# A change to a kernel

A Trainium2 kernel in raw Bass. Each change is traced through the code before it is run; then its result is given, and at the end why.

## The inputs

From the reference program:

~~~python
kernel_name = 'mk_recurrent_d4_jaxref_r8_d4bd1c'
~~~

The reference program's inputs, by name, type and shape:

~~~text
L0_attn_x: float32 [8, 512, 128]
L0_attn_w_attn: float32 [384, 128]
L0_attn_w_proj: float32 [128, 128]
L0_ffn_gate_w: float32 [16, 128]
L0_ffn_expert_bias: float32 [16]
L0_ffn_w_gate: float32 [16, 128, 128]
L0_ffn_w_up: float32 [16, 128, 128]
L0_ffn_w_down: float32 [16, 128, 128]
L0_ffn_shared_gate_w: float32 [128, 128]
L0_ffn_shared_up_w: float32 [128, 128]
L0_ffn_shared_down_w: float32 [128, 128]
L1_attn_qkv_w: float32 [128, 384]
L1_attn_qkv_b: float32 [384]
L1_attn_out_w: float32 [128, 128]
L1_attn_out_b: float32 [128]
L1_ffn_Wg: float32 [8, 128]
L1_ffn_W1: float32 [8, 128, 512]
L1_ffn_W2: float32 [8, 512, 128]
L2_attn_Wq: float32 [128, 128]
L2_attn_Wk: float32 [128, 128]
L2_attn_Wv: float32 [128, 128]
L2_attn_Wo: float32 [128, 128]
L2_attn_bo: float32 [128]
L2_ffn_W_fc: float32 [512, 128]
L2_ffn_ln_w: float32 [512]
L2_ffn_ln_b: float32 [512]
L2_ffn_W_proj: float32 [128, 512]
L3_attn_Wq: float32 [128, 128]
L3_attn_bq: float32 [128]
L3_attn_Wk: float32 [128, 128]
L3_attn_bk: float32 [128]
L3_attn_Wv: float32 [128, 128]
L3_attn_bv: float32 [128]
L3_attn_Wo: float32 [128, 128]
L3_attn_bo: float32 [128]
L3_ffn_router_w: float32 [8, 128]
L3_ffn_w1: float32 [8, 512, 128]
L3_ffn_b1: float32 [8, 512]
L3_ffn_w2: float32 [8, 128, 512]
L3_ffn_b2: float32 [8, 128]
~~~

## The kernel

This version passes the check below. Parts that the changes do not touch are left out, as marked.

~~~python
from contextlib import ExitStack
import numpy as np
import concourse.bass as bass
from concourse import mybir
F32 = mybir.dt.float32
F32R = mybir.dt.float32r
BF16 = mybir.dt.bfloat16
ALU = mybir.AluOpType
ACT = mybir.ActivationFunctionType
AX = mybir.AxisListType
P = 128
D = 128
B, T = 8, 512
NB = T // P
H, HD = 16, 8
# ... lines 16 to 30 left out
        self.sem, self.per = sems.new(name), per
    def now(self, b, n):
        return (b + 1) * self.per + n
# ... lines 34 to 48 left out
    for i in range(NB):
        dve.tensor_scalar(m["xn"][:, i, :], block_of(m["x"], k, i), m["mean_var"][:, i, 0:1],
                          m["rstd"][:, i:i + 1], ALU.subtract, ALU.mult).then_inc(s["xn"].sem, 1)
def prep_gpsimd(pool, s, m, k):
    pool.wait_ge(s["mean_var"].sem, s["mean_var"].now(k, NB))
    pool.sem_inc(m["passed"], 1)
    pool.tensor_scalar(m["var_eps"][:, :], m["mean_var"][:, :, 1], LN_EPS, 1.0, ALU.add,
                       ALU.mult).then_inc(s["var_eps"].sem, 1)
    pool.wait_ge(s["var_eps"].sem, s["var_eps"].now(k, 1))
    pool.tensor_tensor(m["rstd"][:, :], m["var_eps"][:, :], m["minus_half"][:, :],
                       ALU.pow).then_inc(s["rstd"].sem, 1)
def prep_tensor(pe, s, m, k, bank):
    pe.wait_ge(s["xn"].sem, s["xn"].now(k, NB))
# ... lines 62 to 74 stand in the diff
    m["stats"] = sb("stats", [P, NB, 6], F32)
    m["mean_var"] = sb("mean_var", [P, NB, 2], F32)
    m["var_eps"] = sb("var_eps", [P, NB], F32)
    m["rstd"] = sb("rstd", [P, NB], F32)
    m["xn"] = sb("xn", [P, NB, D], F32)
    m["xnT"] = sb("xnT", [P, T], F32)
    m["xnT_hi"] = sb("xnT_hi", [P, T], F32R)
    m["xnT_lo"] = sb("xnT_lo", [P, T], F32R)
def product3(pe, out, w_hi, w_lo, m):
    pe.matmul(out, w_hi, m["xnT_hi"][:, :], start=True, stop=False)
    pe.matmul(out, w_lo, m["xnT_hi"][:, :], start=False, stop=False)
    return pe.matmul(out, w_hi, m["xnT_lo"][:, :], start=False, stop=True)
def split_gpsimd(pool, done, hi, lo, stage, n0):
# ... lines 88 to 90 left out
E8, FC = 8, 4
# ... lines 92 to 97 left out
def softmax_layer(nc, layer, g, d):
    power_law = layer == 3
    with ExitStack() as ctx:
# ... lines 101 to 105 left out
        NPIECE = E8 * FC * P // 512
        wup_hi = sb("wup_hi", [P, E8 * FC * P], F32R)
        wup_lo = sb("wup_lo", [P, E8 * FC * P], F32R)
        wdn = sb("wdn", [P, E8, FC, D], F32)
        wqk_hi = sb("wqk_hi", [P, 2, 4, P], F32R)
        wqk_lo = sb("wqk_lo", [P, 2, 4, P], F32R)
        wv = sb("wv", [P, D], F32)
# ... lines 113 to 117 left out
        b1 = sb("b1", [P, E8, FC], F32)
# ... lines 119 to 150 left out
        NH = len(range(E8 * FC))
        s = signals(sems, layer, **PREP, qk_ps=8, qk_hi=8, qk_lo=8, qm=16, v_ps=1,
# ... lines 153 to 156 left out
                    up=NH, hid=NH, dn=NH, y_mul=E8, y=E8 - 1, gate=1, upd=1, updT=1, x_new=1)
# ... lines 158 to 164 left out
        w_down = sems.new(f"w_down_{layer}")
        block = ctx.enter_context(nc.Block())
        bank = g["bank"]
        QK_SPLITS = 4
        small = [(wv, d["wv"]), (wo, d["wo"]), (wr, d["wr"]), (bqk, d["bqk"]), (bv, d["bv"]),
# ... lines 170 to 173 left out
        N_SPLIT = QK_SPLITS + NPIECE
        N_PIECES = N_SPLIT + E8 * P // 512
        def piece(n):
            if n < QK_SPLITS:
# ... lines 178 to 180 left out
            if n < N_SPLIT:
                c = slice((n - QK_SPLITS) * 512, (n - QK_SPLITS + 1) * 512)
                return wup_hi[:, c], wup_lo[:, c], d["wup"][:, c]
            c = slice((n - N_SPLIT) * 512, (n - N_SPLIT + 1) * 512)
            return select[:, :, :].rearrange("k e p -> k (e p)")[:, c], None, d["select"][:, c]
        def staged(n):
            src = piece(n)[2]
            return stage[n % len(stage)][0:src.shape[0], 0:src.shape[1]]
        @block.sync
        def _(sync):
            for x in s.values():
                sync.sem_inc(x.sem, x.per)
            for tile, src in small:
                sync.dma_start(tile[:], src).then_inc(w_small, 16)
            for n in range(N_PIECES):
# ... lines 196 to 203 stand in the diff
            prep_gpsimd(pool, s, m, 0)
            fills = [(k4[96:P, :, :].bitcast(F32), 1.0), (qm[96:P, :, :].bitcast(F32), 0.0),
                     (neg_max[:, :, :], 0.0), (c_t[:, :].bitcast(F32), 0.0), (lg[:, :, :], -3e38),
                     (two[:, :, :], -3e38), (probs[:, :, 896:1024], 0.0),
                     (vs[:, :, :, :, :].bitcast(F32), 0.0)]
            for par in range(2):
                for j in range(4):
                    c = 64 * (1 - par) + 16 * j
                    fills.append((vs[:, par, :, j, c:c + 16].bitcast(F32), 1.0))
            pool.wait_ge(s["rstd"].sem, s["rstd"].now(0, 1))
            for n, (tile, value) in enumerate(fills):
                if n:
                    pool.wait_ge(setup, n)
                pool.memset(tile, value).then_inc(setup, 1)
            with pool.Fori(0, B) as b:
                def masked(h):
                    gr = h // 4
                    pool.wait_ge(s["qk_lo"].sem, s["qk_lo"].now(b, 2 * gr + 1))
# ... lines 222 to 241 left out
                for gr in range(4):
                    for h in range(4 * gr, 4 * gr + 4):
                        masked_max(h)
                    for h in range(4 * gr + 7, 4 * gr + 11):
                        if 8 <= h < H:
                            pool.wait_ge(s["qm_max"].sem, s["qm_max"].now(b, 4 * gr + 4))
                            masked(h)
                pool.wait_ge(s["qm_max"].sem, s["qm_max"].now(b, 16))
                prep_gpsimd(pool, s, m, b + 1)
                pool.wait_ge(s["gate"].sem, s["gate"].now(b, 1))
                pool.wait_ge(s["updT"].sem, s["updT"].before(b, 1))
                pool.tensor_tensor(upd[:, :], gate[:, :], s_t[:, :], ALU.mult)\
                    .then_inc(s["upd"].sem, 1)
# ... lines 255 to 261 stand in the diff
            act.wait_ge(w_small, N_SMALL)
            act.wait_ge(w_lo, N_SPLIT)
            act.wait_ge(setup, SETUP)
            with act.Fori(0, B) as b:
                act.preload_act_table_set(EXP_LN)
                for n in range(8):
                    a, gr = n % 2, n // 2
                    act.wait_ge(s["qk_ps"].sem, s["qk_ps"].now(b, n + 1))
                    if n == 0:
                        act.wait_ge(s["qm"].sem, s["qm"].before(b, 16))
                        act.wait_ge(s["s_ps"].sem, s["s_ps"].before(b, 48))
                    out = (k4 if a else q4)[0:96, gr, :]
                    act.activation(out, bank[3 + n % 4][0:96, :], ACT.Identity,
                                   bias=bqk[0:96, a, gr:gr + 1]).then_inc(s["qk_hi"].sem, 1)
                def router_exp():
                    act.wait_ge(s["route"].sem, s["route"].now(b, 12))
                    act.activation(lg_exp[:, :, :], lg_rel[:, :, :], ACT.Exp)\
                        .then_inc(s["lg_exp"].sem, 1)
                def max_to_sbuf(gr):
                    act.wait_ge(s["maxT"].sem, s["maxT"].now(b, gr + 1))
                    act.activation(q4[96:112, gr, :], bank[5][96:112, :], ACT.Copy)\
                        .then_inc(s["max_t"].sem, 1)
                def exps(h):
# ... lines 285 to 293 left out
                    for k, (lo, end) in enumerate(HALVES):
# ... lines 295 to 300 left out
                        act.activation(p_hi[:, h % 2, lo:end], probs[:, h % 2, lo:end], ACT.Copy)\
                            .then_inc(s["p_hi"].sem, 1)
                def denominator(gr):
                    rows = slice(64, 128) if gr % 2 == 0 else slice(0, 64)
                    act.wait_ge(s["pv"].sem, s["pv"].now(b, 4 * gr + 4))
                    if gr >= 2:
                        act.wait_ge(s["o_t"].sem, s["o_t"].now(b, gr - 1))
                    else:
                        act.wait_ge(s["o_t"].sem, s["o_t"].before(b, gr + 3))
                    act.activation(den_inv[rows, :], bank[6 + gr % 2][rows, :], ACT.Ln)\
                        .then_inc(s["den_ln"].sem, 1)
                    act.wait_ge(s["den_ln"].sem, s["den_ln"].now(b, gr + 1))
# ... lines 313 to 321 stand in the diff
                        denominator(h // 4 - 1)
                denominator(3)
                def hidden(n):
                    e, f = n // FC, n % FC
                    act.wait_ge(s["up"].sem, s["up"].now(b, n + 1))
                    if n >= 3:
                        act.wait_ge(s["dn"].sem, s["dn"].now(b, n - 2))
                    else:
                        act.wait_ge(s["dn"].sem, s["dn"].before(b, NH - 2 + n))
                    act.activation(hid[:, n % 3, :], bank[n % 3][:, :],
                                   ACT.Gelu if power_law else ACT.Silu,
                                   bias=b1[:, e, f:f + 1] if power_law else 0.0)\
                        .then_inc(s["hid"].sem, 1)
                hidden(0)
                hidden(1)
                act.wait_ge(s["s_ps_out"].sem, s["s_ps_out"].now(b, 1))
                act.wait_ge(s["upd"].sem, s["upd"].before(b, 1))
                act.activation(s_t[:, :], bank[6][:, :], ACT.Identity, bias=bo[:, 0:1])\
                    .then_inc(s["s_t"].sem, 1)
                act.wait_ge(s["cT_ps"].sem, s["cT_ps"].now(b, 1))
                act.wait_ge(s["c_ps"].sem, s["c_ps"].before(b, E8))
# ... lines 343 to 348 stand in the diff
                    if e:
                        act.wait_ge(s["y_mul"].sem, s["y_mul"].now(b, e))
# ... lines 351 to 363 stand in the diff
                dve.wait_ge(w_hi, n + 1)
                hi, lo, _ = piece(n)
                dve.tensor_tensor(lo, staged(n), hi.bitcast(F32), ALU.subtract).then_inc(w_lo, 1)
            dve.wait_ge(w_hi, N_PIECES)
            with dve.Fori(0, B) as b:
                def values():
                    dve.wait_ge(s["v_ps"].sem, s["v_ps"].now(b, 1))
                    dve.wait_ge(s["vs"].sem, s["vs"].before(b, 8))
                    dve.tensor_tensor(v_f[:, :, :],
                                      bank[7][:, :].rearrange("p (i e) -> p i e", i=NB),
                                      bv[:, :].unsqueeze(1).to_broadcast([P, NB, D]), ALU.add)\
                        .then_inc(s["v_f"].sem, 1)
                def group_values(gr):
                    dve.wait_ge(s["v_f"].sem, s["v_f"].now(b, 1))
                    if gr >= 2:
                        dve.wait_ge(s["pv"].sem, s["pv"].now(b, 4 * (gr - 1)))
                    else:
                        dve.wait_ge(s["pv"].sem, s["pv"].before(b, 4 * (gr + 3)))
                    par = gr % 2
                    v = v_f[:, :, 32 * gr:32 * gr + 32].rearrange("p i (j e) -> p i j e", j=4)
                    def part(at):
                        t0 = vs[:, par, 0, 0, 64 * par + at:64 * par + at + HD]
                        return bass.AP(tensor=t0.tensor, offset=t0.offset,
                                       ap=[t0.ap[0], [4 * P, NB], [P + 16, 4], [1, HD]])
                    dve.tensor_copy(part(0), v).then_inc(s["vs"].sem, 1)
                    dve.wait_ge(s["vs"].sem, s["vs"].now(b, 2 * gr + 1))
                    dve.tensor_tensor(part(HD), v, part(0).bitcast(F32), ALU.subtract)\
                        .then_inc(s["vs"].sem, 1)
                def route(n):
                    dve.wait_ge(s["route"].sem, s["route"].now(b, n))
                def route_top():
                    dve.wait_ge(s["lg_ps"].sem, s["lg_ps"].now(b, 1))
                    dve.tensor_copy(lg[:, :, 0:E8],
                                    bank[7][:, 0:NB * E8].rearrange("p (i e) -> p i e", i=NB))\
                        .then_inc(s["route"].sem, 1)
                    route(1)
                    dve.sem_inc(m["passed"], 1)
                    for i in range(NB):
                        dve.max(top[:, i, :], lg[:, i, :]).then_inc(s["route"].sem, 1)
                    route(5)
                    dve.tensor_copy(two[:, :, 0:2], top[:, :, 0:2]).then_inc(s["route"].sem, 1)
                    route(6)
                    dve.sem_inc(m["passed"], 1)
                    for i in range(NB):
                        dve.match_replace(rest[:, i, :], two[:, i, :], lg[:, i, :], 3e38)\
                            .then_inc(s["route"].sem, 1)
                    route(10)
                    dve.tensor_tensor(chosen[:, :, :], rest[:, :, 0:E8], lg[:, :, 0:E8],
                                      ALU.not_equal).then_inc(s["route"].sem, 1)
                    dve.tensor_tensor(lg_rel[:, :, :], lg[:, :, 0:E8],
                                      top[:, :, 0:1].to_broadcast([P, NB, E8]), ALU.subtract)\
                        .then_inc(s["route"].sem, 1)
                def route_rest():
                    dve.wait_ge(s["lg_exp"].sem, s["lg_exp"].now(b, 1))
                    dve.tensor_tensor(c_raw[:, :, :], lg_exp[:, :, :], chosen[:, :, :], ALU.mult)\
                        .then_inc(s["route"].sem, 1)
                    route(13)
                    dve.tensor_reduce(c_sum[:, :], c_raw[:, :, :], AX.X, ALU.add)\
                        .then_inc(s["route"].sem, 1)
                    route(14)
                    dve.reciprocal(c_inv[:, :], c_sum[:, :]).then_inc(s["route"].sem, 1)
                    route(15)
                    dve.wait_ge(s["cT_ps"].sem, s["cT_ps"].before(b, 1))
                    dve.tensor_tensor(c_tok[:, :, :], c_raw[:, :, :],
                                      c_inv[:, :].unsqueeze(2).to_broadcast([P, NB, E8]),
                                      ALU.mult).then_inc(s["route"].sem, 1)
                for n in range(8):
                    a, gr = n % 2, n // 2
                    rows = slice(64, 96) if a == 0 else slice(32, 64)
                    tile = (k4 if a else q4)[:, gr, :]
                    dve.wait_ge(s["qk_hi"].sem, s["qk_hi"].now(b, n + 1))
                    dve.scalar_tensor_tensor(out=tile[rows, :], in0=bank[3 + n % 4][rows, :],
                                             scalar=bqk[rows, a, gr:gr + 1],
                                             in1=tile[rows, :].bitcast(F32), op0=ALU.add,
# ... lines 438 to 446 stand in the diff
                            dve.wait_ge(s["maxT"].sem, s["maxT"].now(b, h // 4))
                        else:
                            dve.wait_ge(s["maxT"].sem, s["maxT"].before(b, 4))
                    for k, i in enumerate(reversed(range(NB))):
                        bk, lo, n = MAX_AT[i]
                        ready = 4 * h + (k + 1 if k < 2 else 4)
                        dve.wait_ge(s["max_ps"].sem, s["max_ps"].now(b, ready))
                        dve.tensor_reduce(neg_max[:, i, 96 + h:97 + h], bank[bk][:, lo:lo + n],
                                          AX.X, ALU.max, negate=True)\
                            .then_inc(s["neg_max"].sem, 1)
                def normalise(gr):
                    num = slice(64, 128) if gr % 2 else slice(0, 64)
                    den = slice(0, 64) if gr % 2 else slice(64, 128)
                    dve.wait_ge(s["den_inv"].sem, s["den_inv"].now(b, gr + 1))
                    if gr == 0:
                        dve.wait_ge(s["s_ps_out"].sem, s["s_ps_out"].before(b, 1))
                    dve.tensor_tensor(o_t[num, gr // 2, :], bank[6 + gr % 2][num, :],
                                      den_inv[den, :], ALU.mult).then_inc(s["o_t"].sem, 1)
                def lower(h):
                    for k, (lo, end) in enumerate(HALVES):
                        dve.wait_ge(s["p_hi"].sem, s["p_hi"].now(b, 2 * h + k + 1))
                        dve.tensor_tensor(p_lo[:, h % 2, lo:end], probs[:, h % 2, lo:end],
                                          p_hi[:, h % 2, lo:end].bitcast(F32), ALU.subtract)\
# ... lines 470 to 477 stand in the diff
                    if h % 4 == 2 and h > 4:
                        normalise(h // 4 - 1)
                        if h // 4 < 3:
                            group_values(h // 4 + 1)
                normalise(3)
                dve.wait_ge(s["c_hi"].sem, s["c_hi"].now(b, 1))
                dve.tensor_tensor(c_t[32:32 + E8, :], bank[7][0:E8, :],
# ... lines 485 to 490 stand in the diff
                        dve.wait_ge(s["gate"].sem, s["gate"].before(b, 1))
                    elif e > 1:
                        dve.wait_ge(s["y"].sem, s["y"].now(b, e - 1))
                    out = y_one[:, :] if e else acc[:, :]
                    if power_law:
                        dve.scalar_tensor_tensor(out=out, in0=bank[3 + e % 2][:, :],
                                                 scalar=b2[:, e:e + 1], in1=c_all[:, :],
                                                 op0=ALU.add, op1=ALU.mult)\
                            .then_inc(s["y_mul"].sem, 1)
                    else:
                        dve.tensor_tensor(out, bank[3 + e % 2][:, :], c_all[:, :], ALU.mult)\
                            .then_inc(s["y_mul"].sem, 1)
                    if e:
                        dve.wait_ge(s["y_mul"].sem, s["y_mul"].now(b, e + 1))
                        dve.tensor_tensor(acc[:, :], acc[:, :], y_one[:, :], ALU.add)\
# ... lines 506 to 512 stand in the diff
                                  ALU.add).then_inc(s["x_new"].sem, 1)
        @block.tensor
        def _(pe):
            prep_tensor(pe, s, m, 0, bank[7])
            pe.wait_ge(w_small, N_SMALL)
            pe.wait_ge(setup, SETUP)
            pe.wait_ge(w_lo, N_SPLIT)
            pe.wait_ge(w_hi, N_PIECES)
            def queries_keys(k, n):
                a, gr = n % 2, n // 2
                if n >= 4:
                    pe.wait_ge(s["qk_lo"].sem, s["qk_lo"].now(k, n - 3))
                elif n < 2:
                    pe.wait_ge(s["y_mul"].sem, s["y_mul"].before(k, E8 - 1 + n))
                elif n == 2:
# ... lines 528 to 532 left out
            def first_queries_keys(k):
                pe.wait_ge(s["xnT_hi"].sem, s["xnT_hi"].now(k, 1))
                pe.wait_ge(s["xnT_lo"].sem, s["xnT_lo"].now(k, 1))
                for n in range(3):
                    queries_keys(k, n)
            first_queries_keys(0)
            with pe.Fori(0, B) as b:
                pe.wait_ge(s["xnT"].sem, s["xnT"].now(b, 1))
                def per_block(w, n, signal):
                    for i in range(NB):
                        last = pe.matmul(bank[7][:, i * n:(i + 1) * n],
                                         m["xnT"][:, i * P:(i + 1) * P], w, start=True, stop=True)
                    last.then_inc(s[signal].sem, 1)
# ... lines 546 to 557 stand in the diff
                            pe.wait_ge(s["max_t"].sem, s["max_t"].now(b, h // 4))
                        pe.matmul(bank[bk][:, lo:lo + n], qm[0:96, h % 8, i * P:(i + 1) * P],
                                  k4[0:96, gr, 0:n], start=True, stop=False)
                        last = pe.matmul(bank[bk][:, lo + i * P:lo + (i + 1) * P],
                                         g["ident_bf"][:, :], g["causal_q"][:, :],
                                         start=False, stop=True)
                        last.then_inc(s["max_ps"].sem, 1)
                def transpose_max(gr):
                    pe.wait_ge(s["neg_max"].sem, s["neg_max"].now(b, 16 * gr + 16))
                    for i in range(NB):
                        last = pe.transpose(bank[5][0:112, i * P:(i + 1) * P], neg_max[:, i, :],
                                            g["ident"][:, :])
                    last.then_inc(s["maxT"].sem, 1)
                def scores(h):
                    gr = h // 4
                    pe.wait_ge(s["qm_max"].sem, s["qm_max"].now(b, h + 1))
                    for c, blocks in enumerate([(0,), (1,), (3, 2)]):
                        if h:
                            pe.wait_ge(s["probs"].sem, s["probs"].now(b, 3 * (h - 1) + c + 1))
                        else:
                            pe.wait_ge(s["hid"].sem, s["hid"].before(b, NH))
# ... lines 579 to 597 left out
                def times_values(h):
                    gr, par = h // 4, h // 4 % 2
                    if h % 4 == 0:
                        pe.wait_ge(s["vs"].sem, s["vs"].now(b, 2 * gr + 2))
                        if gr == 0:
                            pe.wait_ge(s["qk_lo"].sem, s["qk_lo"].now(b, 8))
                        elif gr == 1:
                            pe.wait_ge(s["route"].sem, s["route"].now(b, 1))
                        else:
                            pe.wait_ge(s["o_t"].sem, s["o_t"].now(b, gr - 1))
                    for k, (kb, q0, at) in enumerate(PV_AT):
                        n = T - q0
                        pe.wait_ge(s["p_lo"].sem, s["p_lo"].now(b, 2 * h + 1 + k // 2))
                        pe.matmul(bank[6 + par][:, q0:T], vs[:, par, kb, h % 4, :],
                                  p_hi[:, h % 2, at:at + n], start=h % 4 == 0 and k == 0,
                                  stop=False)
                        last = pe.matmul(bank[6 + par][:, q0:T], vs[:, par, kb, h % 4, :],
# ... lines 615 to 630 stand in the diff
                        max_scores(h + AHEAD_MAX)
                    if h:
# ... lines 633 to 639 stand in the diff
                    else:
                        pe.wait_ge(s["probs"].sem, s["probs"].now(b, 48))
                    c = slice(n * P, (n + 1) * P)
# ... lines 643 to 649 stand in the diff
                pe.matmul(bank[6][:, :], wo[:, 1, :], o_t[:, 1, :], start=False, stop=True)\
                    .then_inc(s["s_ps_out"].sem, 1)
                pe.wait_ge(s["route"].sem, s["route"].now(b, 16))
                for i in range(NB):
                    last = pe.transpose(bank[7][0:E8, i * P:(i + 1) * P], c_tok[:, i, :],
                                        g["ident"][:, :])
                last.then_inc(s["cT_ps"].sem, 1)
                def down(n):
                    e, f = n // FC, n % FC
                    pe.wait_ge(s["hid"].sem, s["hid"].now(b, n + 1))
                    if n == 0:
                        pe.wait_ge(w_down, 16)
                    if f == 0 and e >= 2:
                        pe.wait_ge(s["y_mul"].sem, s["y_mul"].now(b, e - 1))
                    elif n == 0:
                        pe.wait_ge(s["neg_max"].sem, s["neg_max"].now(b, 64))
                    pe.matmul(bank[3 + e % 2][:, :], wdn[:, e, f, :], hid[:, n % 3, :],
                              start=(f == 0), stop=(f == FC - 1)).then_inc(s["dn"].sem, 1)
                def spread(e):
                    if e:
                        pe.wait_ge(s["c_all"].sem, s["c_all"].now(b, e))
                    else:
                        pe.wait_ge(s["c_lo"].sem, s["c_lo"].now(b, 1))
                        pe.wait_ge(s["max_t"].sem, s["max_t"].now(b, 4))
                    pe.matmul(bank[5][:, :], select[:, e, :], c_t[:, :], start=True, stop=True)\
                        .then_inc(s["c_ps"].sem, 1)
# ... lines 676 to 682 stand in the diff
                    if n == 20:
                        prep_tensor(pe, s, m, b + 1, bank[7])
                down(NH - 2)
                down(NH - 1)
                first_queries_keys(b + 1)
                pe.wait_ge(s["upd"].sem, s["upd"].now(b, 1))
                for i in range(NB):
                    last = pe.transpose(bank[6][:, i * P:(i + 1) * P], upd[:, i * P:(i + 1) * P],
                                        g["ident"][:, :])
                last.then_inc(s["updT"].sem, 1)
E16 = 16
ROUTE_SCALE = 2.826
HW = HD + 1
# ... lines 696 to 699 left out
def linear_tiles(m, sb):
    m["e_qk"] = sb("e_qk", [P, 2, 2 * D], F32)
    m["phi"] = sb("phi", [P, 2, 2 * D], F32)
    m["v_one"] = sb("v_one", [P, 2, H, HW], F32)
    m["u"] = sb("u", [P, NB, H * UW], F32)
    m["u_sum"] = sb("u_sum", [P, 2, H * UW], F32)
    m["w"] = sb("w", [P, H * UW], F32)
    m["num"] = sb("num", [P, H, HW], F32)
    m["den"] = sb("den", [P, H], F32)
    m["den_inv"] = sb("den_inv", [P, H], F32)
# ... lines 710 to 716 left out
def linear_scalar(act, s, m, b, i, bank):
# ... lines 718 to 725 left out
    act.activation(m["v_one"][:, i % 2, :, 0:HD],
                   qkv[:, 2 * D:3 * D].rearrange("p (h e) -> p h e", h=H), ACT.Copy)\
# ... lines 728 to 742 left out
def linear_vector_phi(dve, s, m, b, i, bank):
# ... lines 744 to 756 left out
    phi_k = phi[:, D:2 * D].rearrange("p (h d) -> p h d", h=H)
    shape = [P, H, HD, HW]
    dve.tensor_tensor(m["u"][:, i, :].rearrange("p (h d e) -> p h d e", h=H, d=HD),
# ... lines 760 to 762 left out
def linear_vector_out(dve, s, m, b, i, psum, eps):
# ... lines 764 to 774 left out
    dve.tensor_reduce(m["num"][:, :, :],
                      m["w"][:, :].rearrange("p (h d e) -> p h e d", h=H, d=HD), AX.X, ALU.add)\
# ... lines 777 to 785 left out
    dve.tensor_tensor(m["o"][:, i, :].rearrange("p (h e) -> p h e", h=H), m["num"][:, :, 0:HD],
                      m["den_inv"][:, :].unsqueeze(2).to_broadcast([P, H, HD]), ALU.mult)\
        .then_inc(s["o"].sem, 1)
def linear_tensor_qkv(pe, s, m, b, i, bank):
    if i >= 2:
        pe.wait_ge(s["phi"].sem, s["phi"].now(b, i - 1))
    pe.matmul(bank[4 + i % 2][:, 0:3 * D], m["xnT"][:, i * P:(i + 1) * P], m["wqkv"][:, :],
# ... lines 793 to 807 left out
def linear_layer(nc, layer, g, d):
    moe = layer == 0
    with ExitStack() as ctx:
# ... lines 811 to 816 left out
        bank, psum = g["bank"], g["psum"]
        names = dict(PREP, **LIN)
        small = [(m["wqkv"], d["wqkv"]), (m["wo"], d["wo"])]
        if moe:
            NE = E16 + 1
            wup_hi = sb("wup_hi", [P, NE, 2, P], F32R)
            wup_lo = sb("wup_lo", [P, NE, 2, P], F32R)
            wdn = sb("wdn", [P, NE, D], F32)
# ... lines 825 to 847 left out
            names.update(lg_ps=1, lg_exp=1, route=16, cT_ps=1, c_hi=1, c_lo=1, up=NE, silu=NE,
# ... lines 849 to 853 left out
        else:
# ... lines 855 to 878 left out
            names.update(up=4, hid=4, mean_ps=1, cen=4, sq=4, var_ps=1, var_eps_t=1, rstd_t=1,
# ... lines 880 to 889 left out
        w_down = sems.new(f"w_down_{layer}")
# ... lines 891 to 893 left out
        def _(sync):
# ... lines 895 to 898 left out
            if moe:
                for n in range(N_PIECES):
# ... lines 901 to 904 left out
                    if n == 0:
                        sync.dma_start(wdn[:], d["wdn"]).then_inc(w_down, 16)
# ... lines 907 to 928 left out
                prep_gpsimd(pool, s, m, b + 1)
                if not moe:
                    pool.wait_ge(s["var_eps_t"].sem, s["var_eps_t"].now(b, 1))
                    pool.wait_ge(s["z"].sem, s["z"].before(b, 4))
                    pool.tensor_tensor(rstd_t[:, :], var_eps_t[:, :], m["minus_half"][:, :],
                                       ALU.pow).then_inc(s["rstd_t"].sem, 1)
                pool.wait_ge(s["gate"].sem, s["gate"].now(b, 1))
                pool.wait_ge(s["s_t"].sem, s["s_t"].now(b, 1))
                last_use = s["updT" if moe else "x_new"]
                pool.wait_ge(last_use.sem, last_use.before(b, 1))
                pool.tensor_tensor(m["upd"][:, :], m["gate"][:, :], m["s_t"][:, :], ALU.mult)\
                    .then_inc(s["upd"].sem, 1)
# ... lines 941 to 947 stand in the diff
                act.preload_act_table_set(EXP_LN)
                linear_scalar(act, s, m, b, 0, bank)
                linear_scalar(act, s, m, b, 1, bank)
                if moe:
                    act.wait_ge(s["lg_ps"].sem, s["lg_ps"].now(b, 1))
                    act.activation(lg_exp[:, :, :], bank[6][:, 0:NB * E16]
                                   .rearrange("p (i e) -> p i e", i=NB), ACT.Exp, scale=-1.0)\
                        .then_inc(s["lg_exp"].sem, 1)
                linear_scalar(act, s, m, b, 2, bank)
                linear_scalar(act, s, m, b, 3, bank)
                act.wait_ge(s["oT_ps"].sem, s["oT_ps"].now(b, 1))
                act.activation(m["oT"][:, :], bank[6][:, :], ACT.Copy).then_inc(s["oT"].sem, 1)
                if moe:
                    act.wait_ge(s["s_ps_out"].sem, s["s_ps_out"].now(b, 1))
                    act.wait_ge(s["upd"].sem, s["upd"].before(b, 1))
                    act.activation(m["s_t"][:, :], bank[5][:, :], ACT.Copy)\
# ... lines 964 to 966 left out
                    act.activation(c_t[0:E16, :], bank[7][0:E16, :], ACT.Copy)\
                        .then_inc(s["c_hi"].sem, 1)
                    for e in range(NE):
                        act.wait_ge(s["up"].sem, s["up"].now(b, e + 1))
# ... lines 971 to 976 left out
                        if e < E16:
# ... lines 978 to 982 left out
                            act.activation(c_all[:, e % 2, :], bank[5][:, :], ACT.Copy)\
                                .then_inc(s["c_all"].sem, 1)
                else:
                    for c in range(4):
                        act.wait_ge(s["up"].sem, s["up"].now(b, c + 1))
                        if c == 0:
                            act.wait_ge(s["cen"].sem, s["cen"].before(b, 4))
                        act.activation(hid[:, c, :], bank[c][:, :], ACT.Gelu)\
                            .then_inc(s["hid"].sem, 1)
                    for c in range(4):
                        act.wait_ge(s["cen"].sem, s["cen"].now(b, c + 1))
                        if c == 0:
# ... lines 995 to 1001 stand in the diff
                    act.activation(m["gate"][:, :], bank[4][:, :], ACT.Silu)\
                        .then_inc(s["gate"].sem, 1)
                else:
                    act.wait_ge(s["z"].sem, s["z"].now(b, 4))
                    act.activation(m["gate"][:, :], z[:, :, :].rearrange("p i d -> p (i d)"),
                                   ACT.Silu).then_inc(s["gate"].sem, 1)
        def router(dve, b):
            def route(n):
                dve.wait_ge(s["route"].sem, s["route"].now(b, n))
            def done(ins):
                ins.then_inc(s["route"].sem, 1)
            dve.wait_ge(s["lg_exp"].sem, s["lg_exp"].now(b, 1))
# ... lines 1014 to 1043 left out
        def experts(dve, b):
# ... lines 1045 to 1047 left out
            for e in range(NE):
# ... lines 1049 to 1052 left out
                elif e == 0:
                    dve.wait_ge(s["hid"].sem, s["hid"].before(b, E16))
                elif e >= 2:
# ... lines 1056 to 1059 left out
                if not shared:
# ... lines 1061 to 1064 left out
                    elif e == 0:
# ... lines 1066 to 1111 left out
                    .then_inc(s["cen"].sem, 1)
            prep_vector(dve, s, m, b + 1)
            dve.wait_ge(s["var_ps"].sem, s["var_ps"].now(b, 1))
            dve.wait_ge(s["rstd_t"].sem, s["rstd_t"].before(b, 1))
            dve.tensor_scalar(var_eps_t[:, :], bank[6][:, 0:NB], LN_EPS, None, ALU.add)\
                .then_inc(s["var_eps_t"].sem, 1)
            dve.wait_ge(s["dn"].sem, s["dn"].now(b, 1))
            dve.wait_ge(s["rstd_t"].sem, s["rstd_t"].now(b, 1))
            dve.wait_ge(s["gate"].sem, s["gate"].before(b, 1))
            for i in range(NB):
                dve.scalar_tensor_tensor(out=z[:, i, :], in0=bank[4][:, i * P:(i + 1) * P],
                                         scalar=rstd_t[:, i:i + 1], in1=ffn_bias[:, :],
                                         op0=ALU.mult, op1=ALU.add).then_inc(s["z"].sem, 1)
# ... lines 1125 to 1131 stand in the diff
                dve.tensor_copy(select[:, :, :].rearrange("k e p -> k (e p)"), select_raw[:, :])
            else:
                ternary_weights(dve)
            with dve.Fori(0, B) as b:
                linear_vector_phi(dve, s, m, b, 0, bank)
                linear_vector_phi(dve, s, m, b, 1, bank)
                if moe:
                    router(dve, b)
                for i in range(NB):
                    linear_vector_out(dve, s, m, b, i, psum, 1e-6 if moe else 1e-5)
                    if i + 2 < NB:
                        linear_vector_phi(dve, s, m, b, i + 2, bank)
                if moe:
# ... lines 1145 to 1151 stand in the diff
                dve.tensor_tensor(xb, xb, (bank[6] if moe else m["upd"])[:, :]
                                  .rearrange("p (i d) -> p i d", i=NB), ALU.add)\
                    .then_inc(s["x_new"].sem, 1)
        @block.tensor
        def _(pe):
            prep_tensor(pe, s, m, 0, bank[7])
            pe.wait_ge(w_small, N_SMALL)
            pe.wait_ge(setup, 2)
            if not moe:
                pe.wait_ge(ternary, 2)
                pe.matmul(bank[0][:, 0:2], g["ones"][:, :], abs_sum[:, :], start=True, stop=True)\
                    .then_inc(gamma_ps, 1)
                pe.wait_ge(ternary, 11)
# ... lines 1165 to 1169 left out
            with pe.Fori(0, B) as b:
                pe.wait_ge(s["xnT"].sem, s["xnT"].now(b, 1))
# ... lines 1172 to 1179 left out
                if moe:
                    pe.wait_ge(s["x_new"].sem, s["x_new"].before(b, 1))
                    for i in range(NB):
                        last = pe.matmul(bank[6][:, i * E16:(i + 1) * E16],
                                         m["xnT"][:, i * P:(i + 1) * P], wr[:, :],
# ... lines 1185 to 1213 left out
                pe.wait_ge(s["xnT_lo"].sem, s["xnT_lo"].now(b, 1))
                if moe:
# ... lines 1216 to 1221 left out
                    for e in range(NE + 1):
                        if e < NE:
# ... lines 1224 to 1228 left out
                            product3(pe, bank[2 * (e % 2) + 1][:, :], wup_hi[:, e, 1, :],
                                     wup_lo[:, e, 1, :], m).then_inc(s["up"].sem, 1)
# ... lines 1231 to 1238 left out
                        if e:
# ... lines 1240 to 1244 left out
                            if j == 0:
                                pe.wait_ge(w_down, 16)
                            pe.matmul(bank[4][:, :], wdn[:, j, :], hid[:, j % 2, :],
# ... lines 1248 to 1251 left out
                else:
                    pe.wait_ge(s["w"].sem, s["w"].now(b, NB))
                    for c in range(4):
                        pe.matmul(bank[c][:, :], wfc[:, c, :], m["xnT_hi"][:, :], start=True,
                                  stop=False)
                        pe.matmul(bank[c][:, :], wfc[:, c, :], m["xnT_lo"][:, :], start=False,
                                  stop=True).then_inc(s["up"].sem, 1)
# ... lines 1259 to 1289 left out
def constants():
    p = np.arange(P)
    head = np.zeros((P, H), np.float32)
    for h in range(H):
# ... lines 1294 to 1309 left out
def load_constants(nc, ctx, dram):
# ... lines 1311 to 1320 left out
    g["head_mask"] = sb("head_mask", [P, H], F32)
# ... lines 1322 to 1386 left out
def lay_out(a):
# ... lines 1388 to 1401 left out
    up = np.concatenate([a["L0_ffn_w_up"], a["L0_ffn_shared_up_w"][None]])
    down = np.concatenate([a["L0_ffn_w_down"], a["L0_ffn_shared_down_w"][None]])
    r["l0_wup"] = c(np.stack([gate, up], 1).transpose(3, 0, 1, 2).reshape(D, -1))
# ... lines 1405 to 1414 left out
    r["l1_wdn"] = c(a["L1_ffn_W2"].reshape(E8, FC, P, D).transpose(2, 0, 1, 3))
# ... lines 1416 to 1428 left out
    r["l3_b1"] = c(a["L3_ffn_b1"].reshape(E8, FC, P).transpose(2, 0, 1))
    r["l3_wdn"] = c(a["L3_ffn_w2"].transpose(2, 0, 1).reshape(FC, P, E8, D).transpose(1, 2, 0, 3))
# ... lines 1431 to 1443 left out
~~~

## The check

Each version is built for the chip and then run in the instruction-level simulator with its race detector on. The run must end, and the outputs must be finite and agree with the reference within bounds. A version can fail by a data race, a semaphore race, a deadlock, NaN or inf, wrong values, a read of memory that it has not written, or a refusal by the build. The simulator fills memory that was never written with NaN and refuses most reads of bytes that still belong to an earlier tile.

## Change 1, to the kernel above

~~~diff
--- before.py
+++ after.py
@@ -62,13 +62,12 @@
     for i in range(NB):
         last = pe.transpose(bank[:, i * P:(i + 1) * P], m["xn"][:, i, :], m["ident"][:, :])
     last.then_inc(s["xnT_ps"].sem, 1)
-def prep_scalar(act, s, m, k, bank):
+def prep_scalar(act, s, m, k, bank, tile):
     act.wait_ge(s["xnT_ps"].sem, s["xnT_ps"].now(k, 1))
-    act.activation(m["xnT"][:, :], bank[:, :], ACT.Copy).then_inc(s["xnT"].sem, 1)
-    act.activation(m["xnT_hi"][:, :], bank[:, :], ACT.Copy).then_inc(s["xnT_hi"].sem, 1)
-def prep_vector_lo(dve, s, m, k, bank):
+    act.activation(m[tile][:, :], bank[:, :], ACT.Copy).then_inc(s[tile].sem, 1)
+def prep_vector_lo(dve, s, m, k):
     dve.wait_ge(s["xnT_hi"].sem, s["xnT_hi"].now(k, 1))
-    dve.tensor_tensor(m["xnT_lo"][:, :], bank[:, :], m["xnT_hi"][:, :].bitcast(F32),
+    dve.tensor_tensor(m["xnT_lo"][:, :], m["xnT"][:, :], m["xnT_hi"][:, :].bitcast(F32),
                       ALU.subtract).then_inc(s["xnT_lo"].sem, 1)
 PREP = dict(stats=NB, mean_var=NB, var_eps=1, rstd=1, xn=NB, xnT_ps=1, xnT=1, xnT_hi=1, xnT_lo=1)
 def prep_tiles(m, sb):
@@ -196,8 +195,7 @@
                 if n >= len(stage):
                     sync.wait_ge(w_lo, n - len(stage) + 1)
                 sync.dma_start(staged(n), piece(n)[2]).then_inc(w_stage[n % len(stage)], 16)
-                if n == QK_SPLITS:
-                    sync.dma_start(wdn[:], d["wdn"]).then_inc(w_down, 16)
+            sync.dma_start(wdn[:], d["wdn"]).then_inc(w_down, 16)
         SETUP = 8 + 8
         @block.gpsimd
         def _(pool):
@@ -255,7 +253,8 @@
         @block.scalar
         def _(act):
             act.preload_act_table_set(EXP_LN)
-            prep_scalar(act, s, m, 0, bank[7])
+            prep_scalar(act, s, m, 0, bank[7], "xnT")
+            prep_scalar(act, s, m, 0, bank[7], "xnT_hi")
             for n in range(N_PIECES):
                 act.wait_ge(w_stage[n % len(stage)], 16 * (n // len(stage) + 1))
                 act.activation(piece(n)[0], staged(n), ACT.Copy).then_inc(w_hi, 1)
@@ -313,9 +312,10 @@
                     act.activation(den_inv[rows, :], den_inv[rows, :], ACT.Exp, scale=-1.0)\
                         .then_inc(s["den_inv"].sem, 1)
                 max_to_sbuf(0)
-                router_exp()
                 for h in range(H):
                     exps(h)
+                    if h == 2:
+                        router_exp()
                     if h % 4 == 2 and h + 4 < H:
                         max_to_sbuf(h // 4 + 1)
                     if h % 4 == 1 and h > 4:
@@ -343,6 +343,11 @@
                 act.activation(c_t[0:E8, :], bank[7][0:E8, :], ACT.Copy).then_inc(s["c_hi"].sem, 1)
                 for e in range(E8):
                     for f in range(FC):
+                        if e * FC + f == NH - 3:
+                            prep_scalar(act, s, m, b + 1, bank[7], "xnT")
+                        if e * FC + f == NH - 1:
+                            act.wait_ge(s["up"].sem, s["up"].now(b, NH))
+                            prep_scalar(act, s, m, b + 1, bank[7], "xnT_hi")
                         if e or f >= 2:
                             hidden(e * FC + f)
                     act.wait_ge(s["c_ps"].sem, s["c_ps"].now(b, e + 1))
@@ -351,13 +356,12 @@
                     else:
                         act.wait_ge(s["y_mul"].sem, s["y_mul"].before(b, E8))
                     act.activation(c_all[:, :], bank[5][:, :], ACT.Copy).then_inc(s["c_all"].sem, 1)
-                prep_scalar(act, s, m, b + 1, bank[7])
                 act.wait_ge(s["y"].sem, s["y"].now(b, E8 - 1))
                 act.activation(gate[:, :], acc[:, :], ACT.Silu).then_inc(s["gate"].sem, 1)
         @block.vector
         def _(dve):
             prep_vector(dve, s, m, 0)
-            prep_vector_lo(dve, s, m, 0, bank[7])
+            prep_vector_lo(dve, s, m, 0)
             dve.wait_ge(w_small, N_SMALL)
             dve.wait_ge(setup, SETUP)
             for n in range(N_SPLIT):
@@ -438,9 +442,6 @@
                                              op1=ALU.subtract).then_inc(s["qk_lo"].sem, 1)
                     if n == 3:
                         values()
-                group_values(0)
-                group_values(1)
-                route_top()
                 def neg_maxima(h):
                     if h % 4 == 0:
                         if h:
@@ -470,8 +471,13 @@
                             .then_inc(s["p_lo"].sem, 1)
                 for h in range(AHEAD_MAX):
                     neg_maxima(h)
-                route_rest()
+                group_values(0)
+                group_values(1)
                 for h in range(H):
+                    if h == 1:
+                        route_top()
+                    if h == 4:
+                        route_rest()
                     if h + AHEAD_MAX < H:
                         neg_maxima(h + AHEAD_MAX)
                     lower(h)
@@ -485,6 +491,8 @@
                                   c_t[0:E8, :].bitcast(F32), ALU.subtract)\
                     .then_inc(s["c_lo"].sem, 1)
                 for e in range(E8):
+                    if e == E8 - 1:
+                        prep_vector_lo(dve, s, m, b + 1)
                     dve.wait_ge(s["dn"].sem, s["dn"].now(b, FC * (e + 1)))
                     dve.wait_ge(s["c_all"].sem, s["c_all"].now(b, e + 1))
                     if e == 0:
@@ -506,7 +514,6 @@
                             .then_inc(s["y"].sem, 1)
                     if e == 2:
                         prep_vector(dve, s, m, b + 1)
-                prep_vector_lo(dve, s, m, b + 1, bank[7])
                 dve.wait_ge(s["updT"].sem, s["updT"].now(b, 1))
                 xb = g["x"][:, bass.ds(b * NB, NB), :]
                 dve.tensor_tensor(xb, xb, bank[6][:, :].rearrange("p (i d) -> p i d", i=NB),
@@ -546,12 +553,12 @@
                 def max_scores(h):
                     gr = h // 4
                     pe.wait_ge(s["qm"].sem, s["qm"].now(b, h + 1))
-                    if h == 0:
-                        pe.wait_ge(s["qk_lo"].sem, s["qk_lo"].now(b, 8))
                     for k, i in enumerate(reversed(range(NB))):
                         bk, lo, n = MAX_AT[i]
                         n = max(n, 256)
-                        if h and k < 3:
+                        if h == 0 and k < 3:
+                            pe.wait_ge(s["qk_lo"].sem, s["qk_lo"].now(b, 5 + k))
+                        elif k < 3:
                             pe.wait_ge(s["neg_max"].sem,
                                        s["neg_max"].now(b, 4 * (h - 1) + (k + 1 if k < 2 else 4)))
                         if h and h % 4 == 0 and k == 2:
@@ -615,16 +622,15 @@
                                          p_lo[:, h % 2, at:at + n], start=False,
                                          stop=h % 4 == 3 and k == 3)
                     last.then_inc(s["pv"].sem, 1)
+                per_block(wv[:, :], D, "v_ps")
                 for n in range(3, 8):
                     queries_keys(b, n)
-                    if n == 3:
-                        per_block(wv[:, :], D, "v_ps")
                 pe.wait_ge(s["v_f"].sem, s["v_f"].now(b, 1))
                 per_block(wr[:, :], E8, "lg_ps")
                 for h in range(4):
                     max_scores(h)
+                max_scores(4)
                 transpose_max(0)
-                max_scores(4)
                 for h in range(H):
                     scores(h)
                     if h + AHEAD_MAX < H:
@@ -633,7 +639,6 @@
                         times_values(h - 1)
                     if h % 4 == 2 and h + 4 < H:
                         transpose_max(h // 4 + 1)
-                times_values(H - 1)
                 def up(n):
                     if n >= 3:
                         pe.wait_ge(s["hid"].sem, s["hid"].now(b, n - 2))
@@ -643,7 +648,9 @@
                     product3(pe, bank[n % 3][:, :], wup_hi[:, c], wup_lo[:, c], m)\
                         .then_inc(s["up"].sem, 1)
                 AHEAD = 3
-                for n in range(AHEAD):
+                up(0)
+                times_values(H - 1)
+                for n in range(1, AHEAD):
                     up(n)
                 pe.wait_ge(s["o_t"].sem, s["o_t"].now(b, 4))
                 pe.matmul(bank[6][:, :], wo[:, 0, :], o_t[:, 0, :], start=True, stop=False)
@@ -676,7 +683,7 @@
                 for n in range(NH):
                     if n >= AHEAD:
                         up(n)
-                    if n % FC == 2:
+                    if n % FC == 3:
                         spread(n // FC)
                     if n >= 2:
                         down(n - 2)
@@ -941,7 +948,8 @@
         @block.scalar
         def _(act):
             act.preload_act_table_set(EXP_LN)
-            prep_scalar(act, s, m, 0, bank[7])
+            prep_scalar(act, s, m, 0, bank[7], "xnT")
+            prep_scalar(act, s, m, 0, bank[7], "xnT_hi")
             act.wait_ge(w_small, N_SMALL)
             act.wait_ge(setup, 2)
             with act.Fori(0, B) as b:
@@ -995,7 +1003,8 @@
                             act.wait_ge(s["var_ps"].sem, s["var_ps"].before(b, 1))
                         act.activation(sq[:, c, :], cen[:, c, :], ACT.Square)\
                             .then_inc(s["sq"].sem, 1)
-                prep_scalar(act, s, m, b + 1, bank[7])
+                prep_scalar(act, s, m, b + 1, bank[7], "xnT")
+                prep_scalar(act, s, m, b + 1, bank[7], "xnT_hi")
                 act.wait_ge(s["upd"].sem, s["upd"].before(b, 1))
                 if moe:
                     act.wait_ge(s["dn"].sem, s["dn"].now(b, NE))
@@ -1125,7 +1134,7 @@
         @block.vector
         def _(dve):
             prep_vector(dve, s, m, 0)
-            prep_vector_lo(dve, s, m, 0, bank[7])
+            prep_vector_lo(dve, s, m, 0)
             dve.wait_ge(w_small, N_SMALL)
             dve.wait_ge(setup, 2)
             if moe:
@@ -1145,7 +1154,7 @@
                     experts(dve, b)
                 else:
                     normed(dve, b)
-                prep_vector_lo(dve, s, m, b + 1, bank[7])
+                prep_vector_lo(dve, s, m, b + 1)
                 update = s["updT" if moe else "upd"]
                 dve.wait_ge(update.sem, update.now(b, 1))
                 xb = g["x"][:, bass.ds(b * NB, NB), :]
~~~

### Trace

1. Hunks in order.
 - prep_scalar takes a tile name and does one copy. prep_vector_lo reads `m["xnT"]` instead of bank 7.
 - The `wdn` load moves behind the loop over pieces.
 - ACT: the prologue calls prep_scalar twice; `router_exp()` moves into h == 2; the two prep copies move to hidden items NH-3 and NH-1, the second behind `up` NH.
 - DVE: `group_values(0/1)` move after the first neg_maxima calls, `route_top` to h == 1, `route_rest` to h == 4, prep_vector_lo to e == E8-1.
 - PE, max_scores(0): the single `qk_lo` 8 wait becomes waits of 5+k for k < 3.
 - PE, order: `per_block(wv)` goes before queries_keys 3..7; `max_scores(4)` goes before `transpose_max(0)`; up(0) goes before times_values(15); spread moves to n % 4 == 3.
 - Linear layers: the same prep call changes, nothing else.

2. Does prep_vector_lo see finished xnT? It waits `s["xnT_hi"].now(k, 1)`. Both copies are on ACT, xnT first, and the Trainium skill gives ScalarE a strict FIFO queue with increments firing on instruction completion. Both operands are in SBUF, F32 and a bitcast F32, starting at partition 0, so they are legal. Is xnT overwritten too early? The next xnT copy waits for `xnT_ps`, which follows `xn` from DVE, and prep_vector comes later on DVE than the previous prep_vector_lo. Closed.

3. xnT_hi at item 31: `act.wait_ge(s["up"].sem, s["up"].now(b, NH))` comes first, so the last product3 has read both halves. DVE writes xnT_lo only after xnT_hi. Bank 7 is read by ACT until item 31; its next PE writer is `per_block(wv)` of b+1, and first_queries_keys(b+1) has waited for xnT_hi and xnT_lo by then. Closed by those two waits.

4. The `wdn` move: the PE waits for `w_down` 16 at down(0), and the sync queue reaches the load after all pieces, whose `w_lo` and staging waits do not depend on wdn in the printed lines. No cycle there.

5. `per_block(wv)` early: it needs xnT and bank 7, both covered in step 3. Then queries_keys(7) waits for `qk_lo` 4; DVE does n = 0..3 and then values(), which needs v_ps, already issued. `per_block(wr)` waits for v_f, which values() raises. No cycle.

6. max_scores(0) with `qk_lo` 5, 6, 7: queries use `bank[3 + n % 4]`, so n = 4, 5, 6 are in banks 3, 4, 5. MAX_AT is left out, so the bank of each k is not printed. The `ready` counts (1, 2, 4, 4) show that k = 2 and k = 3 share a wait, and the `max_t` wait at k == 2 fits bank 5, the bank that transpose_max writes. The data for h = 0 is k4 group 0, finished at `qk_lo` 2. For h = 12, group 3 needs `qk_lo` 8; the PE has waited on `neg_max` counts raised by DVE after all eight `qk_lo` instructions in its FIFO. No fault appears in the printed lines.

7. The swap of `max_scores(4)` and `transpose_max(0)`. The question is whether max_scores(4) waits for anything transpose_max(0) produces. Run h = 4, b = 0:
 - k = 0 waits for `neg_max` 4*3+1 = 13, k = 1 for 14. DVE can give those from neg_maxima(3).
 - k = 2 waits for `neg_max` 16, also from neg_maxima(3).
 - Then `if h and h % 4 == 0 and k == 2:` is true (4 % 4 == 0), and its body is `pe.wait_ge(s["max_t"].sem, s["max_t"].now(b, h // 4))`, that is now(0, 1) = per + 1.

8. Who raises max_t? The sync block pre-increments by `x.per`, giving per, one short. The next increment is in max_to_sbuf(0) on ACT, behind `act.wait_ge(s["maxT"].sem, s["maxT"].now(b, gr + 1))` = per + 1. maxT is raised only by `last.then_inc(s["maxT"].sem, 1)` in transpose_max. Its first call, transpose_max(0), now stands after max_scores(4) in the same PE program. The wait therefore holds the PE before the instruction that would release it. The skill lets the PE pull only LDWEIGHTS ahead; a later transpose cannot pass a blocked wait and raise maxT.

9. Could another path raise either count? transpose_max(1) is issued at h == 2 of the later loop, after the stall. max_to_sbuf(1) is behind it on ACT. DVE does not help: neg_maxima(4) has `dve.wait_ge(s["maxT"].sem, s["maxT"].now(b, h // 4))` = maxT 1, and it also belongs to the first AHEAD_MAX calls (max_scores(0..4) precede the loop, so AHEAD_MAX fits 5). ACT stands in max_to_sbuf(0), PE in max_scores(4), DVE in neg_maxima(4). The cycle is PE max_t → ACT maxT → PE.

10. Contrast with later groups: in the loop, max_scores(8) is issued at h = 3, after transpose_max(1) at h = 2; max_scores(12) at h = 7, after transpose_max(2) at h = 6. Only group 0 is reversed.

11. Remaining places, briefly.
 - route_top at DVE h = 1: PE times_values(4) needs route 1 and comes later, at scores(5). ACT router_exp at h == 2 needs route 12, raised at DVE h = 1, whose predecessors are lower(0) and neg_maxima(5); no added cycle shows.
 - group_values(0), now after neg_maxima(4), would inherit the stall.
 - spread(e) at n % 4 == 3 precedes down(4e+1); y_mul(e) needs c_all(e+1) and dn 4(e+1). down(8) at n = 10 waits for y_mul 1, needing spread(0) at n = 3. In order.
 - up(0) before times_values(15): bank 0 is guarded by the same probs waits, partly left out.
 - DVE prep_vector_lo before the last y_mul needs only `up` 32 and ACT items 29 and 31; item 31's `up` is issued before down(30), so no cycle shows.

12. Weighing: the printed waits give no certain race or build refusal before this point. The wait cycle of steps 7 to 9 occurs on every schedule, in the first trip of the first softmax layer. The forecast is that the run will stop with PE, ACT and DVE waiting on each other.

Verdict before the run: it deadlocks (chance of passing: 2 in 100).

### Result

The version deadlocked.

~~~text
DeadlockException: Deadlock detected!
simulate(): machine quiescent with 22 timeline(s) still parked — deadlock:
  Core 0: ACT waits for PE, PE waits for ACT.
  The program has branches, so an instruction said to be still to come may never run.
  Core 0: ACT is stuck at I-1912 (Activation, kernel.py:281): maxT_1 (Sem121) is 4 and must be >= 5.
~~~

## Trying a fix

Steps 7 to 9 found this cycle: ACT, in `max_to_sbuf(0)`, sees `maxT_1` at its pre-increment 4 and needs 5, while `transpose_max(0)` stands behind `max_scores(4)` on the PE. A repair can issue that transpose first; dropping the `max_t` wait would leave bank 5 unguarded.

~~~diff
--- before.py
+++ after.py
@@ -630,6 +630,6 @@
                 for h in range(4):
                     max_scores(h)
+                transpose_max(0)
                 max_scores(4)
-                transpose_max(0)
                 for h in range(H):
                     scores(h)
~~~

`transpose_max(0)` needs only `neg_max` 16, which `neg_maxima(0)` to `neg_maxima(3)` raise, so `maxT`, then `max_t`, can rise before `max_scores(4)` waits. The order is that of the passing kernel and adds no count or space. The remaining risk is a fault that the stall hid, in the moved routing, the `qk_lo` waits 5 to 7, the later `spread` or the split prep copies. Their printed waits line up, so a pass is likely. Chance of passing: 87 in 100.

The patched version passed the check.

The run confirms that restoring the order of `transpose_max(0)` and `max_scores(4)` ends the stall; the patched version was not run on a chip. The patch cures the fault and gives up only that swap. Splitting `max_scores(4)` after k == 1 might keep part of the changed order, but no run tested it. That the dropped wait would leave "bank 5 unguarded" rests on the left-out MAX_AT.

## Why change 1 failed

The deciding rule is the code's waits plus program order: a wait cannot be met by an instruction that stands behind it on the same engine, even when the signal passes through another engine. The kernel before the change called `transpose_max(0)` first, and that order protected the wait for `max_t`. The Trainium skill lets PE pull LDWEIGHTS ahead while matmuls keep order, so a chip would hang too (not run).

The trace in hindsight. Steps 7 and 8 decided it, with the right cause.

Step 8, "maxT is raised only by" `transpose_max`: `sync.sem_inc(x.sem, x.per)` raises it too, by 4, the value in the message.

Step 11, "needs only `up` 32 and ACT items 29 and 31": ACT also passes `hidden(29)` and `hidden(30)` first, which wait for `dn` 27 and 28; still no cycle.

Step 12, "PE, ACT and DVE waiting on each other": the cycle is PE and ACT; DVE waits for `maxT`, and neither of their two waits is on DVE.

Step 6 rested on the left-out MAX_AT, and steps 9 and 10 on the left-out AHEAD_MAX. The patched version keeps the finer `qk_lo` waits, the late `route_top` and the moved prep copies, so the simulator accepts those changes together; it prints neither value.

To carry over. When two calls on one engine are swapped, list every wait inside the call moved earlier, with the conditional ones that the loop index it gets turns on, and follow each through the other engines to see whether its signal starts in the call moved later.
